# A change to a kernel

A Trainium2 kernel in raw Bass. Each change is traced through the code before it is run; then its result is given, and at the end why.

## The inputs

From the reference program:

~~~python
kernel_name = 'mk_adj_preln_d2_adj_r2_4a706d'
_drawn_inputs = setup_inputs
def setup_inputs(seed: int=0):
    np.random.seed(seed)
    _w = jnp.asarray
    def _rec_inputs():
        import jax
        import jax.numpy as jnp
        _gk = jax.random.key(seed)
        x = -0.0002928 + 1 * jax.random.normal(jax.random.fold_in(_gk, 1), (32, 256, 256), jnp.float32)
        _a = jax.random.bernoulli(jax.random.fold_in(_gk, 2), 0.015625, (32, 256, 256))
        _a = jnp.logical_or(_a, jnp.swapaxes(_a, -1, -2))
        _a = jnp.logical_or(_a, jnp.eye(256, dtype=bool))
        adj = _a.astype(jnp.int32)
        return (x, adj)
    x, adj = _rec_inputs()
    def _L0_gnn_setup():
        import jax, jax.numpy as jnp
        import numpy as np
        ALPHA = 0.2
        def _leaky(x):
            return jnp.where(x >= 0, x, ALPHA * x)
        key = jax.random.key(seed)
        k1, k2, k3, k4 = jax.random.split(key, 4)
        B, N, F_in, F_out = (4, 1024, 256, 256)
        h = jax.random.normal(k1, (B, N, F_in), dtype=jnp.float32)
        W = jax.random.normal(k2, (F_in, F_out), dtype=jnp.float32) * 0.05
        a = jax.random.normal(k3, (2 * F_out, 1), dtype=jnp.float32) * 0.05
        adj = jax.random.randint(k4, (B, N, N), 0, 2, dtype=jnp.int32)
        return {'h': h, 'W': W, 'a': a, 'adj': adj}
    _L0_gnn_all = _L0_gnn_setup()
    _L0_gnn_in = {k: v for k, v in _L0_gnn_all.items() if k in ('W', 'a')}
    del _L0_gnn_all
    def _L1_gnn_setup():
        import jax, jax.numpy as jnp
        import numpy as np
        B, N, H, NH = (8, 512, 256, 8)
        DK = H // NH
        key = jax.random.key(seed)
        ks = jax.random.split(key, 6)
        x = jax.random.normal(ks[0], (B, N, H), dtype=jnp.float32)
        adj = jax.random.randint(ks[1], (B, N, N), 0, 2, dtype=jnp.int32)
        adj = jnp.maximum(adj, jnp.eye(N, dtype=jnp.int32)[None])
        s = 1.0 / np.sqrt(H)
        Wq = jax.random.normal(ks[2], (H, H), dtype=jnp.float32) * s
        Wk = jax.random.normal(ks[3], (H, H), dtype=jnp.float32) * s
        Wv = jax.random.normal(ks[4], (H, H), dtype=jnp.float32) * s
        Wg = jax.random.normal(ks[5], (H, 2 * H), dtype=jnp.float32) * (1.0 / np.sqrt(2 * H))
        bg = jnp.zeros((H,), dtype=jnp.float32)
        return {'x': x, 'adj': adj, 'Wq': Wq, 'Wk': Wk, 'Wv': Wv, 'Wg': Wg, 'bg': bg}
    _L1_gnn_all = _L1_gnn_setup()
    _L1_gnn_in = {k: v for k, v in _L1_gnn_all.items() if k in ('Wq', 'Wk', 'Wv', 'Wg', 'bg')}
    del _L1_gnn_all
    return {'x': x, 'adj': adj, 'L0_gnn_W': _L0_gnn_in['W'], 'L0_gnn_a': _L0_gnn_in['a'], 'L1_gnn_Wq': _L1_gnn_in['Wq'], 'L1_gnn_Wk': _L1_gnn_in['Wk'], 'L1_gnn_Wv': _L1_gnn_in['Wv'], 'L1_gnn_Wg': _L1_gnn_in['Wg'], 'L1_gnn_bg': _L1_gnn_in['bg']}
def setup_inputs(seed=0):
    import zlib
    import numpy as np
    out = dict(_drawn_inputs(seed))
    spreads = {'L1_gnn_bg': (0.0, 0.539)}
    factors = {}
    for name, (base, spread) in spreads.items():
        noise = np.random.default_rng([zlib.crc32(name.encode()), seed]).standard_normal(out[name].shape)
        drawn = base * np.exp(spread * noise) if base else spread * noise
        out[name] = jnp.asarray(drawn.astype(out[name].dtype))
    for name, factor in factors.items():
        out[name] = (out[name] * factor).astype(out[name].dtype)
    return out
~~~

## The kernel

This version passes the check below. Parts that the changes do not touch are left out, as marked.

~~~python
import concourse.bass as bass
from concourse import mybir
from contextlib import ExitStack
def gnn_kernel(nc: bass.Bass, x, adj, w0, a0, wq, wk, wv, wg, bg, out):
    f32, f32r, bf16, i32 = mybir.dt.float32, mybir.dt.float32r, mybir.dt.bfloat16, mybir.dt.int32
    ALU = mybir.AluOpType
    ACT = mybir.ActivationFunctionType
    B, N, F = x.shape
    P = 128
    NH = 8
    DK = F // NH
    PAIRS = B // 2
    T = 2 * N // P
    NT = 2 * N
    FT = F // P
    HG = P // DK
    UN = 2 * NH
    NEG = -1e30
    BIG = 3e38
    SLOPE = 0.2
    EPS = 1e-5
    EMAX = 1e18
    SCALE = float(DK) ** -0.5
    KR = 3 * DK
    KM = KR + 2
    FIRST = 3
    HEADS = [g + HG * f for g in range(HG) for f in range(FT)]
    PTS = 6
# ... lines 29 to 32 left out
    with ctx:
        def sb(name, shape, dt):
            return ctx.enter_context(nc.sbuf_tensor(name, shape, dt))
        def sem(name):
            return ctx.enter_context(nc.semaphore(name))
        def sems(name, n):
            return [sem(f"{name}{k}") for k in range(n)]
# ... lines 40 to 47 left out
        nbg = sb("nbg", [P, FT], f32)
        eps = sb("eps", [P, 1], f32)
        tiny = sb("tiny", [1, 64], f32)
        X = sb("X", [P, T, F], f32)
        ADJ = sb("ADJ", [P, T, N], i32)
        CL = sb("CL", [P, T, N], bf16)
        CLT = sb("CLT", [P, T, N], bf16)
        M1 = [sb(f"M1_{k}", [P, T, N], bf16) for k in range(2)]
        MN = [sb(f"MN_{k}", [P, T, N], bf16) for k in range(2)]
        XN = sb("XN", [P, T, F], f32)
        HTh, HTl = sb("HTh", [P, FT, NT], f32r), sb("HTl", [P, FT, NT], f32r)
        WH = sb("WH", [P, T, F + 2], f32)
        E0 = sb("E0", [P, T, N], f32)
        OUT = sb("OUT", [P, T, F], f32)
        X1 = [sb(f"X1_{k}", [P, T, F], f32) for k in range(2)]
        H2h = [sb(f"H2h_{k}", [P, FT, NT], f32r) for k in range(2)]
        H2l = [sb(f"H2l_{k}", [P, FT, NT], f32r) for k in range(2)]
        PRK = sb("PRK", [P, FT, NT], f32)
        QS = [sb(f"QS_{k}", [P, NH, NT], f32r) for k in range(2)]
        KS = [sb(f"KS_{k}", [P, NH, NT], f32r) for k in range(2)]
        V = [sb(f"V_{k}", [P, T, F], f32) for k in range(2)]
        bst = sb("bst", [P, T, 6], f32)
        mv = sb("mv", [P, T, 2], f32)
        rstd = sb("rstd", [P, T], f32)
        mx0 = sb("mx0", [P, T], f32)
        nm0 = sb("nm0", [P, T], f32)
        nmr = sb("nmr", [P, T], f32)
# ... lines 75 to 77 left out
        NM = sb("NM", [P, T, NH], f32)
        MH, ML = sb("MH", [NH, N], f32r), sb("ML", [NH, N], f32r)
        PT = [sb(f"PT{k}", [P, 2 * N], f32) for k in range(PTS)]
        RI = sb("RI", [P, FT, N], f32)
        C = sb("C", [P, FT, NT], f32)
        Ch, Cl = sb("Ch", [P, FT, NT], f32r), sb("Cl", [P, FT, NT], f32r)
        D = sb("D", [P, FT, NT], f32)
        G = sb("G", [P, FT, NT], f32)
        PR = [[WH[:, :, :].rearrange("p t f -> p (t f)")[:, 0:FT * NT].rearrange("p (f n) -> p f n", f=FT),
               E0[:, :, :].rearrange("p (f t) n -> p f (t n)", f=FT)],
              [PRK[:, :, :], G[:, :, :]]]
        def bank(name):
            return ctx.enter_context(nc.psum_tensor(name, [P, 512], f32))
        G0, G1, S0, S1, T0, T1, BC, BR = [bank(n) for n in ("G0", "G1", "S0", "S1", "T0", "T1", "BC", "BR")]
        SB, TB = [S0, S1], [T0, T1]
        c_made, w_in, a_in, wa_made, w_tr, w_hi, w_lo, ks_ones, bg_neg = [
            sem(n) for n in ("c_made", "w_in", "a_in", "wa_made", "w_tr", "w_hi", "w_lo", "ks_ones", "bg_neg")]
        x_in, adj_in, out_done = sem("x_in"), sem("adj_in"), sem("out_done")
        stacked = [sems(n, HG) for n in ("q_stacked", "k_stacked")]
        max_in = sems("max_in", 2)
        ln_bst, ln_mv, ln_log, ln_rstd, ln_xn = [sems(n, 2) for n in ("ln_bst", "ln_mv", "ln_log", "ln_rstd", "ln_xn")]
        h_t, h_hi, h_lo = sems("h_t", 4), sems("h_hi", 4), sems("h_lo", 4)
        xn_sub, ln_nmr = sem("xn_sub"), sem("ln_nmr")
# ... lines 101 to 117 left out
        def count(pair, k=1, per=1):
            base, off = pair
            c = off * per + k
            if base is None:
                return c if off >= 0 else 0
            rows = base if per == 1 else base * per
            return rows + c if c else rows
        def of_unit(pair, u):
            return count(pair, u // 4 + 1, 4)
        held = [0]
        def hold(dve, pair):
            if pair[0] is not None:
                held[0] = (held[0] + 1) % 64
                dve.memset(tiny[:, held[0]:held[0] + 1], 0.0)
        def pipeline(eng, body):
            for n in range(FIRST):
                body((None, n), n % 2, n >= 0, n >= 1, n >= 2, True)
            with eng.Fori(FIRST, PAIRS - 2, 2) as i:
                for d in (0, 1):
                    body((i, d), (FIRST + d) % 2, True, True, True, True)
            for n in range(PAIRS - 1, PAIRS + 2):
                body((None, n), n % 2, n < PAIRS, n <= PAIRS, True, n + 1 < PAIRS)
        def following(pair):
            return pair[0], pair[1] + 1
        def prev(pair, n=1):
            return pair[0], pair[1] - n
        def pair_index(pair):
            base, off = pair
            return off if base is None else base + off if off else base
        block = ctx.enter_context(nc.Block())
        @block.sync
        def _(sp):
            stage = {"wq": XN[:, 0:2, :], "wk": XN[:, 2:4, :], "wv": E0[:, 0:2, :]}
            sp.dma_start(X[:, :, :], x_v[0]).then_inc(x_in, 16)
            sp.dma_start(ADJ[:, :, :], adj_v[0]).then_inc(adj_in, 16)
            sp.dma_start(WH[:, 0:2, 0:F], w0.rearrange("(f p) o -> p f o", p=P)).then_inc(a_in, 16)
            sp.dma_start(E0[:, 2:4, :], a0.rearrange("(j o) u -> u j o", j=2).broadcast_to([P, 2, F])).then_inc(a_in, 16)
            for name, w in (("wq", wq), ("wk", wk), ("wv", wv)):
                sp.dma_start(stage[name], w.rearrange("(f p) c -> p f c", p=P)).then_inc(w_in, 16)
            sp.dma_start(G[:, :, :], wg.rearrange("(f p) c -> p f c", p=P)).then_inc(w_in, 16)
            with nc.allow_non_contiguous_dma(reason="256 numbers, once"):
                sp.dma_start(rstd[:, 0:2], bg.rearrange("(f p) -> p f", p=P)).then_inc(a_in, 16)
            def maximum_rows(a, pair, par):
                sp.wait_ge(m_hi, count(pair, a + 1, 2))
                sp.dma_start(QS[par][KR:KR + 1, :, a * N:(a + 1) * N].bitcast(f32), MH[:, :].bitcast(f32)).then_inc(max_in[a], 16)
                sp.wait_ge(m_lo, count(pair, a + 1, 2))
                sp.dma_start(QS[par][KR + 1:KR + 2, :, a * N:(a + 1) * N].bitcast(f32), ML[:, :].bitcast(f32)).then_inc(max_in[a], 16)
            def stack(n, pair, par, between=None):
                dst, parts = ((QS, (0, 0, 1)), (KS, (0, 1, 0)))[n]
                sp.wait_ge(qk_hi, count(pair, 2 * n + 2, 4))
                sp.wait_ge(qk_lo, count(pair, 2 * n + 2, 4))
                for g in range(HG):
                    for j in range(3):
                        sp.dma_start(dst[par][j * DK:(j + 1) * DK, g:NH:HG, :].bitcast(f32),
                                     PR[n][parts[j]][g * DK:(g + 1) * DK, :, :]).then_inc(stacked[n][g], 16)
                    if g == 1 and between is not None:
                        maximum_rows(1, between, 1 - par)
            def body(i, par, A, Bs, Cs, more):
                b, c = prev(i), prev(i, 2)
                if A and more:
                    sp.wait_ge(adj_cut, count(i))
                    sp.wait_ge(mn_made, count(i))
                    sp.dma_start(ADJ[:, :, :], adj_v[pair_index(following(i))]).then_inc(adj_in, 16)
                if Bs:
                    maximum_rows(0, b, 1 - par)
                if Cs:
                    for h in range(2):
                        sp.wait_ge(fin, count(c, h + 1, 2))
                        sp.dma_start(out_v[pair_index(c)][:, 2 * h:2 * h + 2, :],
                                     OUT[:, 2 * h:2 * h + 2, :]).then_inc(out_done, 16)
                if A and more:
                    sp.wait_ge(x1_kept, count(i))
                    sp.wait_ge(ln_xn[1], count(i))
                    sp.dma_start(X[:, :, :], x_v[pair_index(following(i))]).then_inc(x_in, 16)
                if A:
                    stack(0, i, par, b if Bs else None)
                    stack(1, i, par)
                elif Bs:
                    maximum_rows(1, b, 1 - par)
            pipeline(sp, body)
            sp.wait_ge(out_done, 2 * 16 * PAIRS)
        @block.gpsimd
        def _(pool):
            pool.memset(ident[:, :], 0.0).then_inc(c_made, 1)
            pool.memset(identb[:, :], 0.0).then_inc(c_made, 1)
            pool.memset(ones[:, :], 1.0).then_inc(c_made, 1)
            pool.memset(eps[:, :], EPS).then_inc(c_made, 1)
            pool.wait_ge(c_made, 4)
            for m in (ident, identb):
                pool.affine_select(out=m[:, :], in_=m[:, :], compare_op=ALU.not_equal, fill=1.0, base=0,
                                   pattern=[[-1, P]], channel_multiplier=1).then_inc(c_made, 1)
            pool.wait_ge(w_tr, 5)
            def over(column, n):
                return column.broadcast_to([P, T, n])
            def normalise(pair):
                pool.wait_ge(ln_rstd[0], count(pair))
                pool.wait_ge(h_t[3], count(prev(pair)))
                pool.tensor_tensor(XN[:, :, :], X[:, :, :], over(mv[:, :, 0:1], F), ALU.subtract).then_inc(xn_sub, 1)
                pool.wait_ge(xn_sub, count(pair))
                pool.tensor_tensor(XN[:, :, :], XN[:, :, :], over(rstd[:, :].rearrange("p (t u) -> p t u", u=1), F),
                                   ALU.mult).then_inc(ln_xn[0], 1)
            def c_low(a, pair):
                s = slice(a * N, (a + 1) * N)
                pool.wait_ge(c_hi, count(pair, a + 1, 2))
                pool.tensor_tensor(Cl[:, :, s], C[:, :, s], Ch[:, :, s].bitcast(f32), ALU.subtract).then_inc(c_lo, 1)
            def difference(a, pair, par):
                s = slice(a * N, (a + 1) * N)
                if a == 0:
                    pool.wait_ge(r_t, count(prev(pair), 2, 2))
                pool.tensor_tensor(D[:, :, s], H2h[par][:, :, s].bitcast(f32), C[:, :, s], ALU.subtract).then_inc(d_sub, 1)
                pool.wait_ge(d_sub, count(pair, a + 1, 2))
                pool.tensor_tensor(D[:, :, s], D[:, :, s], H2l[par][:, :, s].bitcast(f32), ALU.add).then_inc(d_made, 1)
            def body(i, par, A, Bs, Cs, more):
                b, c = prev(i), prev(i, 2)
                if Cs:
                    c_low(1, c)
                if A:
                    for a in range(2):
                        pool.wait_ge(e0_rinv, count(i, a + 1, 2))
                        pool.tensor_tensor(WH[:, 2 * a:2 * a + 2, 0:F], WH[:, 2 * a:2 * a + 2, 0:F],
                                           ri0[:, 2 * a:2 * a + 2].rearrange("p (t u) -> p t u", u=1).broadcast_to([P, 2, F]),
                                           ALU.mult).then_inc(wh_norm, 1)
                if Cs:
                    difference(1, c, par)
                if A:
                    for h in range(2):
                        pool.wait_ge(hp_x, count(i, h + 1, 2))
                        s = slice(2 * h, 2 * h + 2)
                        pool.tensor_tensor(X[:, s, :], X[:, s, :], XN[:, s, :], ALU.add).then_inc(x1_made, 1)
                    if more:
                        normalise(following(i))
                if Bs:
                    c_low(0, b)
                    difference(0, b, 1 - par)
            normalise((None, 0))
            pipeline(pool, body)
        @block.scalar
        def _(act):
            act.preload_act_table_set("natural_log_exp_and_others")
            act.wait_ge(c_made, 6)
            srcs = [(S0, wqh), (S1, wkh), (T0, wvh)]
            for n, (ps, dst) in enumerate(srcs):
                act.wait_ge(w_tr, n + 1)
                act.activation(dst[:, :, :].rearrange("p f o -> p (f o)"), ps[:, :], ACT.Copy).then_inc(w_hi, 1)
            for n, ps in enumerate((BC, BR)):
                act.wait_ge(w_tr, 4 + n)
                act.activation(wgh[:, 2 * n:2 * n + 2, :].rearrange("p f o -> p (f o)"), ps[:, :], ACT.Copy).then_inc(w_hi, 1)
            act.wait_ge(wa_made, 4)
            act.activation(w0h[:, :, :], WH[:, 0:2, :], ACT.Copy).then_inc(w_hi, 1)
            act.wait_ge(bg_neg, 1)
            def inv_std(k, pair):
                act.wait_ge(ln_mv[k], count(pair))
                act.activation(rstd[:, :], mv[:, :, 1], ACT.Ln, bias=eps[:, 0:1]).then_inc(ln_log[k], 1)
                act.wait_ge(ln_log[k], count(pair))
                act.activation(rstd[:, :], rstd[:, :], ACT.Exp, scale=-0.5).then_inc(ln_rstd[k], 1)
            def relu_hi(layer, f, pair, dst):
                act.wait_ge(h_t[2 * layer + f], count(pair))
                act.activation(dst[:, f, :], (G0, G1)[f][:, :], ACT.Relu).then_inc(h_hi[2 * layer + f], 1)
            def exps(u, pair):
                act.wait_ge(st_mm[u % 4], of_unit(pair, u))
                if u >= PTS:
                    act.wait_ge(pv_mm, count(pair, (u - PTS) // 4 + 1, 4))
                else:
                    act.wait_ge(pv_mm, count(prev(pair), (max(w for w in range(UN) if w % PTS == u)) // 4 + 1, 4))
                act.activation(PT[u % PTS][:, :], TB[u % 2][:, :], ACT.Exp, scale=SCALE).then_inc(p_exp[u % 4], 1)
            def inv_sum(a, pair):
                act.wait_ge(pv_mm, count(pair, 2 * a + 2, 4))
                act.wait_ge(c_out, count(pair if a else prev(pair), 1 if a else 2, 2))
                act.activation(RI[:, :, :].rearrange("p f n -> p (f n)"), BR[:, :], ACT.Ln).then_inc(r_log, 1)
                act.wait_ge(r_log, count(pair, a + 1, 2))
                act.activation(RI[:, :, :], RI[:, :, :], ACT.Exp, scale=-1.0).then_inc(r_inv, 1)
            def c_high(a, pair):
                act.wait_ge(c_out, count(pair, a + 1, 2))
                act.activation(Ch[:, :, a * N:(a + 1) * N], C[:, :, a * N:(a + 1) * N], ACT.Copy).then_inc(c_hi, 1)
            def gate_exp(o, pair):
                act.wait_ge(z_mm, count(pair, o + 1, 2))
                act.activation(G[:, o, :], (BC, BR)[o][:, :], ACT.Exp, bias=nbg[:, o:o + 1], scale=-1.0).then_inc(z_exp, 1)
            def gate_log(o, pair):
                act.wait_ge(g_cut, count(pair, o + 1, 2))
                act.activation(G[:, o, :], G[:, o, :], ACT.Ln).then_inc(g_log, 1)
            def gate_inv(o, pair):
                act.wait_ge(g_log, count(pair, o + 1, 2))
                act.activation(G[:, o, :], G[:, o, :], ACT.Exp, scale=-1.0).then_inc(g_made, 1)
            def column_mask(t, pair):
                act.wait_ge(wh_out, count(pair, t + 1, 4))
                act.activation(E0[:, t, :], E0[:, t, :], ACT.Identity, bias=WH[:, t, F + 1:F + 2]).then_inc(e0_add, 1)
            def column_exps(a, pair):
                act.wait_ge(e0_leaky, count(pair, a + 1, 2))
# ... lines 306 to 308 left out
            def value_out(n, pair, par):
                act.wait_ge(v_mm, count(pair, n + 1, 2))
                act.activation(V[par][:, 2 * n:2 * n + 2, :].rearrange("p t f -> p (t f)"), (G0, G1)[n][:, :], ACT.Copy).then_inc(v_out, 1)
            def qk_high(n, pair):
                act.wait_ge(qk_mm, count(pair, n + 1, 4))
                act.activation(PR[n // 2][0][:, n % 2, :].bitcast(f32r), (G0, G1)[n % 2][:, :], ACT.Copy).then_inc(qk_hi, 1)
            def product_out(t, pair):
                act.wait_ge(wh_mm, count(pair, t + 1, 4))
                if t == 0:
                    for g in range(HG):
                        act.wait_ge(stacked[0][g], count(prev(pair), 48, 48))
                act.activation(WH[:, t, :], (G1, G0)[t % 2][:, 0:F + 2], ACT.Copy).then_inc(wh_out, 1)
            def body(i, par, A, Bs, Cs, more):
                b, c = prev(i), prev(i, 2)
                if Bs:
                    value_out(0, b, 1 - par)
                    value_out(1, b, 1 - par)
                for n in range(8):
                    if Cs:
                        exps(NH + n, c)
                        if n == 1:
                            c_high(0, c)
                    if A and n in (1, 2):
                        relu_hi(0, n - 1, i, HTh)
                    if A and n == 4:
                        act.wait_ge(adj_t, count(i))
                        act.wait_ge(m1_made, count(b))
# ... lines 336 to 362 left out
                if A:
                    for h in range(2):
                        act.wait_ge(hp_mm, count(i, h + 1, 2))
                        act.activation(XN[:, 2 * h:2 * h + 2, :].rearrange("p t f -> p (t f)"), (G0, G1)[h][:, :], ACT.Relu,
                                       scale=1.0 - SLOPE).then_inc(hp_relu, 1)
                if Bs:
                    exps(0, b)
                    exps(1, b)
                    exps(2, b)
                    exps(3, b)
                if A:
                    inv_std(1, i)
                    act.wait_ge(ln_nmr, count(i))
                    for t in range(T):
                        last = act.activation(XN[:, t, :], X[:, t, :], ACT.Identity, bias=nmr[:, t:t + 1], scale=rstd[:, t:t + 1])
                    last.then_inc(ln_xn[1], 1)
                    relu_hi(1, 0, i, H2h[par])
                    relu_hi(1, 1, i, H2h[par])
                if Bs:
                    exps(4, b)
                    exps(5, b)
                for n in range(4):
                    if A:
                        qk_high(n, i)
                    if Bs and n < 2:
                        exps(6 + n, b)
                    if n == 3 and more:
                        inv_std(0, following(i))
                if Bs:
                    inv_sum(0, b)
            inv_std(0, (None, 0))
            pipeline(act, body)
        @block.vector
        def _(dve):
            for k in range(2):
                last = dve.memset(KS[k][KR:KM, :, :].bitcast(f32), 1.0)
            last.then_inc(ks_ones, 1)
            dve.wait_ge(a_in, 48)
            for j in range(2):
                for f in range(FT):
                    dve.tensor_tensor_reduce(out=C[:, j, f * F:(f + 1) * F], in0=WH[:, f, 0:F], in1=E0[:, 2 + j, :], scale=1.0, scalar=0.0,
                                             op0=ALU.mult, op1=ALU.add, accum_out=WH[:, f, F + j:F + j + 1]).then_inc(wa_made, 1)
            dve.tensor_scalar(nbg[:, :], rstd[:, 0:2], -1.0, None, ALU.mult).then_inc(bg_neg, 1)
            for n, (ps, hi, lo) in enumerate(((S0, wqh, wql), (S1, wkh, wkl), (T0, wvh, wvl))):
                dve.wait_ge(w_hi, n + 1)
                dve.tensor_tensor(lo[:, :, :].rearrange("p f o -> p (f o)"), ps[:, :],
                                  hi[:, :, :].rearrange("p f o -> p (f o)").bitcast(f32), ALU.subtract).then_inc(w_lo, 1)
            for n, ps in enumerate((BC, BR)):
                dve.wait_ge(w_hi, 4 + n)
                dve.tensor_tensor(wgl[:, 2 * n:2 * n + 2, :].rearrange("p f o -> p (f o)"), ps[:, :],
                                  wgh[:, 2 * n:2 * n + 2, :].rearrange("p f o -> p (f o)").bitcast(f32), ALU.subtract).then_inc(w_lo, 1)
            dve.wait_ge(w_hi, 6)
            dve.wait_ge(wa_made, 4)
            dve.tensor_tensor(w0l[:, :, :], WH[:, 0:2, :], w0h[:, :, :].bitcast(f32), ALU.subtract).then_inc(w_lo, 1)
            dve.wait_ge(bg_neg, 1)
            def stats(k, src, pair, tiles):
                for t in tiles:
                    last = dve.bn_stats(bst[:, t, :], src[:, t, :])
                if t < T - 1:
                    return
                last.then_inc(ln_bst[k], 1)
                dve.wait_ge(ln_bst[k], count(pair))
                dve.wait_ge(ln_xn[1 - k], count(pair if k else prev(pair)))
                hold(dve, pair)
                for t in range(T):
                    last = dve.bn_aggr(mv[:, t, :], bst[:, t, :])
                last.then_inc(ln_mv[k], 1)
            def relu_lo(layer, pair, dst, hi):
                for f in range(FT):
                    dve.wait_ge(h_hi[2 * layer + f], count(pair))
                    dve.scalar_tensor_tensor(out=dst[:, f, :], in0=(G0, G1)[f][:, :], scalar=0.0, in1=hi[:, f, :].bitcast(f32),
                                             op0=ALU.max, op1=ALU.subtract).then_inc(h_lo[2 * layer + f], 1)
            def qk_low(n, pair):
                dve.wait_ge(qk_hi, count(pair, n + 1, 4))
                dve.tensor_tensor(PR[n // 2][1][:, n % 2, :].bitcast(f32r), (G0, G1)[n % 2][:, :],
                                  PR[n // 2][0][:, n % 2, :], ALU.subtract).then_inc(qk_lo, 1)
            def score_max(u, pair, par):
                a, h = u // NH, HEADS[u % NH]
                if u == 0:
                    dve.wait_ge(s_mm[u % 4], of_unit(pair, u))
                    dve.wait_ge(m_t, count(prev(pair), 2, 2))
                    hold(dve, pair)
                else:
                    dve.wait_ge(s_mm[u % 4], of_unit(pair, u))
                    hold(dve, pair)
                for t in range(2):
                    ps = SB[u % 2][:, t * N:(t + 1) * N]
                    last = dve.tensor_tensor_reduce(out=ps, in0=ps, in1=MN[par][:, 2 * a + t, :],
                                                    scale=-1.0, scalar=BIG, op0=ALU.add, op1=ALU.min,
                                                    accum_out=NM[:, 2 * a + t, h:h + 1])
                last.then_inc(s_max[u % 4], 1)
            def max_parts(a, pair, ps):
                dve.wait_ge(m_t, count(pair, a + 1, 2))
                dve.wait_ge(max_in[1 - a], count(pair if a else prev(pair), 32, 32))
                dve.tensor_copy(MH[:, :], ps[0:NH, 0:N]).then_inc(m_hi, 1)
                dve.wait_ge(m_hi, count(pair, a + 1, 2))
                dve.tensor_tensor(ML[:, :], ps[0:NH, 0:N], MH[:, :].bitcast(f32), ALU.subtract).then_inc(m_lo, 1)
            def attention_out(a, pair):
                dve.wait_ge(r_inv, count(pair, a + 1, 2))
                if a == 0:
                    dve.wait_ge(z_mm, count(prev(pair), 2, 2))
                    dve.wait_ge(r_made, count(prev(pair), 2, 2))
                    dve.wait_ge(c_lo, count(prev(pair), 2, 2))
                dve.tensor_tensor(C[:, :, a * N:(a + 1) * N], BC[:, :].rearrange("p (f n) -> p f n", f=FT), RI[:, :, :],
                                  ALU.mult).then_inc(c_out, 1)
            def gate_cut(o, pair):
                dve.wait_ge(z_exp, count(pair, o + 1, 2))
                dve.tensor_scalar(G[:, o, :], G[:, o, :], EMAX, 1.0, ALU.min, ALU.add).then_inc(g_cut, 1)
# ... lines 471 to 474 left out
            def mix_sum(o, pair):
                dve.wait_ge(gd_made, count(pair, o + 1, 2))
                dve.tensor_tensor(D[:, o, :], D[:, o, :], C[:, o, :], ALU.add).then_inc(r_made, 1)
            def output(h, pair, par):
                dve.wait_ge(r_t, count(pair, h + 1, 2))
                if h == 0:
                    dve.wait_ge(out_done, count(prev(pair), 32, 32))
                dve.tensor_tensor(OUT[:, 2 * h:2 * h + 2, :].rearrange("p t f -> p (t f)"), (G0, G1)[h][:, :],
                                  X1[par][:, 2 * h:2 * h + 2, :].rearrange("p t f -> p (t f)"), ALU.add).then_inc(fin, 1)
# ... lines 484 to 491 left out
            def body(i, par, A, Bs, Cs, more):
# ... lines 493 to 557 left out
                    dve.wait_ge(x1_made, count(i, 1, 2))
                    stats(1, X, i, (0, 1))
                    dve.wait_ge(x1_made, count(i, 2, 2))
                    stats(1, X, i, (2, 3))
                if Cs:
                    mix_sum(0, c)
                if A:
                    dve.wait_ge(ln_rstd[1], count(i))
                    dve.scalar_tensor_tensor(out=nmr[:, :], in0=mv[:, :, 0], scalar=-1.0, in1=rstd[:, :], op0=ALU.mult,
                                             op1=ALU.mult).then_inc(ln_nmr, 1)
                if Cs:
                    mix_sum(1, c)
                if Bs:
                    score_max(NH + 1, b, bp)
                    score_max(NH + 2, b, bp)
                if Cs:
                    output(0, c, par)
                    output(1, c, par)
                if Bs:
                    score_max(NH + 3, b, bp)
                if A:
                    dve.wait_ge(fin, count(c, 2, 2))
                    dve.tensor_copy(X1[par][:, :, :], X[:, :, :]).then_inc(x1_kept, 1)
                    relu_lo(1, i, H2l[par], H2h[par])
                if Bs:
                    score_max(NH + 4, b, bp)
                    score_max(NH + 5, b, bp)
                if A:
                    qk_low(0, i)
                if Bs:
                    score_max(NH + 6, b, bp)
                if more:
                    dve.wait_ge(x_in, count(following(i), 16, 16))
                    stats(0, X, following(i), (0, 1))
                if A:
                    qk_low(1, i)
                if Bs:
# ... lines 595 to 600 left out
                    max_parts(1, b, S0)
                if A:
                    qk_low(3, i)
                    dve.tensor_scalar(M1[par][:, :, :], CLT[:, :, :], 0.0, NEG, ALU.is_equal, ALU.mult).then_inc(m1_made, 1)
                if Bs:
                    attention_out(0, b)
            dve.wait_ge(x_in, 16)
            stats(0, X, (None, 0), range(T))
            pipeline(dve, body)
        @block.tensor
        def _(pe):
            pe.wait_ge(c_made, 6)
            srcs = ((16, S0, XN[:, 0:2, :]), (32, S1, XN[:, 2:4, :]), (48, T0, E0[:, 0:2, :]),
                    (64, BC, G[:, :, 0:F]), (64, BR, G[:, :, F:2 * F]))
            pe.wait_ge(w_in, 64)
            for _, ps, src in srcs:
                for f in range(FT):
                    for o in range(FT):
                        last = pe.transpose(ps[:, f * F + o * P:f * F + (o + 1) * P], src[:, o, f * P:(f + 1) * P], ident[:, :])
                last.then_inc(w_tr, 1)
            pe.wait_ge(w_lo, 6)
            pe.wait_ge(ks_ones, 1)
            def split(ps, tiles, first, end, late=3, only=None):
                orders = (((0, 2), (1, 2)), ((0, 3),)) if late == 3 else (((0, 2), (0, 3)), ((1, 2),))
                for n, products_ in enumerate(orders):
                    if only is None or only == n:
                        for k, tile in enumerate(tiles):
                            for m, (l, r) in enumerate(products_):
                                last = pe.matmul(ps, tile[l], tile[r], start=first and n + k + m == 0,
                                                 stop=end and n == 1 and k == len(tiles) - 1)
                return last
            def feature_transposes(layer, f, ps):
                for t in range(T):
                    last = pe.transpose(ps[:, t * P:(t + 1) * P], XN[:, t, f * P:(f + 1) * P], ident[:, :])
                last.then_inc(h_t[2 * layer + f], 1)
            def scores(u, pair, par):
                a, h = u // NH, HEADS[u % NH]
                if u < NH and u % 2 == 0:
                    pe.wait_ge(stacked[0][h % HG], count(pair, 48, 48))
                    pe.wait_ge(stacked[1][h % HG], count(pair, 48, 48))
                if u % NH == 0:
                    pe.wait_ge(m_lo, count(pair if u else prev(pair), 1 if u else 2, 2))
                if u >= 2:
                    pe.wait_ge(s_max[(u - 2) % 4], of_unit(pair, u - 2))
                else:
                    pe.wait_ge(s_max[(UN + u - 2) % 4], of_unit(prev(pair), UN + u - 2))
                for t in range(2):
                    last = pe.matmul(SB[u % 2][:, t * N:(t + 1) * N], QS[par][0:KR, h, a * N + t * P:a * N + (t + 1) * P],
                                     KS[par][0:KR, h, a * N:(a + 1) * N], start=True, stop=True)
                last.then_inc(s_mm[u % 4], 1)
            def scores_t(u, pair, par):
                a, h = u // NH, u % NH
                if h == 0:
                    pe.wait_ge(max_in[a], count(pair, 32, 32))
                    pe.wait_ge(m1_made, count(pair))
                if u >= 2:
                    pe.wait_ge(p_exp[(u - 2) % 4], of_unit(pair, u - 2))
                else:
                    pe.wait_ge(p_exp[(UN + u - 2) % 4], of_unit(prev(pair), UN + u - 2))
                ps = TB[u % 2]
                pe.matmul(ps[:, :], identb[:, :], M1[par][:, 2 * a:2 * a + 2, :].rearrange("p t n -> p (t n)"),
                          start=True, stop=False)
                for t in range(2):
                    last = pe.matmul(ps[:, t * N:(t + 1) * N], KS[par][0:KM, h, a * N + t * P:a * N + (t + 1) * P],
                                     QS[par][0:KM, h, a * N:(a + 1) * N], start=False, stop=(t == 1))
                last.then_inc(st_mm[u % 4], 1)
            def weighted(g, pair, par):
                a, o = g // 2, g % 2
                if o == 0:
                    if a == 0:
                        pe.wait_ge(z_exp, count(prev(pair), 2, 2))
                    else:
                        pe.wait_ge(c_out, count(pair, 1, 2))
                for rhs_ones in (False, True):
                    ps = BR if rhs_ones else BC
                    for t in range(2):
                        for k in range(HG):
                            u = 4 * g + k
                            if t == 0 and not rhs_ones:
                                pe.wait_ge(p_exp[u % 4], of_unit(pair, u))
                            lhs = ones[:, :] if rhs_ones else V[par][:, 2 * a + t, o * P + k * DK:o * P + (k + 1) * DK]
                            last = pe.matmul(ps[k * DK:(k + 1) * DK, o * N:(o + 1) * N], lhs, PT[u % PTS][:, t * N:(t + 1) * N],
                                             start=(t == 0), stop=(t == 1))
                last.then_inc(pv_mm, 1)
            def max_transposes(a, pair):
                for u in range(NH * a + 4, NH * a + NH):
                    pe.wait_ge(s_max[u % 4], of_unit(pair, u))
                for t in range(2):
                    last = pe.transpose(S0[0:NH, t * P:(t + 1) * P], NM[:, 2 * a + t, :], ident[:, :])
                last.then_inc(m_t, 1)
            def gate(o, half, par, only=None):
                hi, lo = (H2h[par], H2l[par]) if half == "x" else (Ch, Cl)
                k = FT if half == "x" else 0
                return split((BC, BR)[o][:, :], [(wgh[:, f + k, o * P:(o + 1) * P], wgl[:, f + k, o * P:(o + 1) * P],
                                                  hi[:, f, :], lo[:, f, :]) for f in range(FT)],
                             half == "x", half == "c", only=only)
# ... lines 697 to 707 left out
            def qk_product(n, pair, par):
                ps, o = (G0, G1)[n % 2], n % 2
                if n < 2:
                    pe.wait_ge(h_lo[2 + n], count(pair))
                else:
                    pe.wait_ge(qk_lo, count(pair, n - 1, 4))
                wh_, wl_ = ((wqh, wql), (wkh, wkl))[n // 2]
                tiles = [(wh_[:, f, o * P:(o + 1) * P], wl_[:, f, o * P:(o + 1) * P], H2h[par][:, f, :], H2l[par][:, f, :])
                         for f in range(FT)]
                split(ps[:, :], tiles, True, True, only=0)
                if n == 0:
                    pe.wait_ge(h_lo[3], count(pair))
                split(ps[:, :], tiles, True, True, only=1).then_inc(qk_mm, 1)
# ... lines 721 to 733 left out
            def body(i, par, A, Bs, Cs, more):
# ... lines 735 to 780 left out
                        last = pe.transpose(G1[:, t * P:(t + 1) * P], WH[:, t, F:F + 1].broadcast_to([P, P]), ident[:, :])
                    last.then_inc(sib_t, 1)
                if Cs:
                    pe.wait_ge(c_out, count(c, 2, 2))
                    gate(0, "x", par)
                    gate(1, "x", par)
                    pe.wait_ge(c_hi, count(c, 2, 2))
                    gate(0, "c", par, only=0)
                    pe.wait_ge(c_lo, count(c, 2, 2))
                    gate(0, "c", par, only=1).then_inc(z_mm, 1)
                if Bs:
                    scores(5, b, bp)
                    scores(6, b, bp)
                if Cs:
                    gate(1, "c", par, only=0)
                if Bs:
                    scores(7, b, bp)
                if Cs:
# ... lines 799 to 806 left out
                if Bs:
                    scores(NH, b, bp)
                    scores(NH + 1, b, bp)
                    scores_t(0, b, bp)
                    scores_t(1, b, bp)
                    scores_t(2, b, bp)
                    scores_t(3, b, bp)
                    scores(NH + 2, b, bp)
                    pe.wait_ge(v_out, count(b, 2, 2))
                    weighted(0, b, bp)
                if Cs:
                    pe.wait_ge(r_made, count(c, 2, 2))
                    for h in range(2):
                        if A:
                            pe.wait_ge(hp_x, count(i, h + 1, 2))
# ... lines 822 to 824 left out
                if A:
                    pe.wait_ge(ln_xn[1], count(i))
                    for f in range(FT):
                        pe.wait_ge(hp_x, count(i, f + 1, 2))
                        pe.wait_ge(fin, count(c, f + 1, 2))
                        feature_transposes(1, f, (G0, G1)[f])
                if Bs:
                    for n in range(4, 6):
                        scores_t(n, b, bp)
                        scores(NH + n, b, bp)
                for n in range(4):
                    if A and n == 0:
                        pe.wait_ge(h_hi[2], count(i))
                        pe.wait_ge(h_hi[3], count(i))
                    if A:
                        qk_product(n, i, par)
                    if Bs:
                        if n < 2:
                            scores_t(6 + n, b, bp)
                            scores(NH + 6 + n, b, bp)
                        elif n == 3:
                            max_transposes(1, b)
                            weighted(1, b, bp)
            pipeline(pe, body)
_INS = ["x", "adj", "L0_gnn_W", "L0_gnn_a", "L1_gnn_Wq", "L1_gnn_Wk", "L1_gnn_Wv", "L1_gnn_Wg", "L1_gnn_bg"]
def kernel(**inputs):
# ... lines 851 to 856 left out
    for name in _INS:
        a = _np.ascontiguousarray(inputs[name])
        arrays[f"in_{name}"] = a
        args.append(nc.dram_tensor(f"in_{name}", a.shape, _mybir.dt.from_np(a.dtype), kind="ExternalInput").ap())
    shape = inputs["x"].shape
    args.append(nc.dram_tensor("out_dram", shape, _mybir.dt.from_np(_np.dtype("float32")), kind="ExternalOutput").ap())
# ... lines 863 to 866 left out
~~~

## The check

Each version is built for the chip and then run in the instruction-level simulator with its race detector on. The run must end, and the outputs must be finite and agree with the reference within bounds. A version can fail by a data race, a semaphore race, a deadlock, NaN or inf, wrong values, a read of memory that it has not written, or a refusal by the build. The simulator fills memory that was never written with NaN and refuses most reads of bytes that still belong to an earlier tile. The race detector takes semaphore waits and drains, with what follows from them, as order. Queue order serves between TensorE's matmuls and transposes, except in the row-tile case below; on another engine it does not order a compute instruction's write after an earlier compute instruction's read, whatever the distance. It also counts as data races, when nothing orders them, two engines on one PSUM bank and 32-partition quadrant, reads included; two matmuls from different row tiles of one tiling mode into one bank and quadrant; and two Pool instructions in which different Q7 cores both read or both write the same 16 partitions, the cores being counted from each operand's start partition. A wait on an engine's compute instruction covers its earlier compute instructions. Most reads of SBUF or PSUM bytes last written under another tensor's name are refused, padding included.

## Change 1, to the kernel above

~~~diff
--- before.py
+++ after.py
@@ -90,8 +90,9 @@
             return ctx.enter_context(nc.psum_tensor(name, [P, 512], f32))
         G0, G1, S0, S1, T0, T1, BC, BR = [bank(n) for n in ("G0", "G1", "S0", "S1", "T0", "T1", "BC", "BR")]
         SB, TB = [S0, S1], [T0, T1]
-        c_made, w_in, a_in, wa_made, w_tr, w_hi, w_lo, ks_ones, bg_neg = [
-            sem(n) for n in ("c_made", "w_in", "a_in", "wa_made", "w_tr", "w_hi", "w_lo", "ks_ones", "bg_neg")]
+        c_made, a_in, wa_made, w_tr, w_hi, w_lo, ks_ones, bg_neg = [
+            sem(n) for n in ("c_made", "a_in", "wa_made", "w_tr", "w_hi", "w_lo", "ks_ones", "bg_neg")]
+        w_in = sems("w_in", 4)
         x_in, adj_in, out_done = sem("x_in"), sem("adj_in"), sem("out_done")
         stacked = [sems(n, HG) for n in ("q_stacked", "k_stacked")]
         max_in = sems("max_in", 2)
@@ -147,21 +148,21 @@
         block = ctx.enter_context(nc.Block())
         @block.sync
         def _(sp):
-            stage = {"wq": XN[:, 0:2, :], "wk": XN[:, 2:4, :], "wv": E0[:, 0:2, :]}
+            stage = {"wq": D[:, 0, :], "wk": D[:, 1, :], "wv": E0[:, 0:2, :].rearrange("p f c -> p (f c)")}
             sp.dma_start(X[:, :, :], x_v[0]).then_inc(x_in, 16)
             sp.dma_start(ADJ[:, :, :], adj_v[0]).then_inc(adj_in, 16)
             sp.dma_start(WH[:, 0:2, 0:F], w0.rearrange("(f p) o -> p f o", p=P)).then_inc(a_in, 16)
             sp.dma_start(E0[:, 2:4, :], a0.rearrange("(j o) u -> u j o", j=2).broadcast_to([P, 2, F])).then_inc(a_in, 16)
-            for name, w in (("wq", wq), ("wk", wk), ("wv", wv)):
-                sp.dma_start(stage[name], w.rearrange("(f p) c -> p f c", p=P)).then_inc(w_in, 16)
-            sp.dma_start(G[:, :, :], wg.rearrange("(f p) c -> p f c", p=P)).then_inc(w_in, 16)
             with nc.allow_non_contiguous_dma(reason="256 numbers, once"):
-                sp.dma_start(rstd[:, 0:2], bg.rearrange("(f p) -> p f", p=P)).then_inc(a_in, 16)
+                sp.dma_start(nmr[:, 0:2], bg.rearrange("(f p) -> p f", p=P)).then_inc(a_in, 16)
             def maximum_rows(a, pair, par):
                 sp.wait_ge(m_hi, count(pair, a + 1, 2))
                 sp.dma_start(QS[par][KR:KR + 1, :, a * N:(a + 1) * N].bitcast(f32), MH[:, :].bitcast(f32)).then_inc(max_in[a], 16)
                 sp.wait_ge(m_lo, count(pair, a + 1, 2))
                 sp.dma_start(QS[par][KR + 1:KR + 2, :, a * N:(a + 1) * N].bitcast(f32), ML[:, :].bitcast(f32)).then_inc(max_in[a], 16)
+            for n, (name, w) in enumerate((("wq", wq), ("wk", wk), ("wv", wv))):
+                sp.dma_start(stage[name].rearrange("p (f c) -> p f c", f=FT), w.rearrange("(f p) c -> p f c", p=P)).then_inc(w_in[n], 16)
+            sp.dma_start(G[:, :, :], wg.rearrange("(f p) c -> p f c", p=P)).then_inc(w_in[3], 16)
             def stack(n, pair, par, between=None):
                 dst, parts = ((QS, (0, 0, 1)), (KS, (0, 1, 0)))[n]
                 sp.wait_ge(qk_hi, count(pair, 2 * n + 2, 4))
@@ -206,7 +207,10 @@
             for m in (ident, identb):
                 pool.affine_select(out=m[:, :], in_=m[:, :], compare_op=ALU.not_equal, fill=1.0, base=0,
                                    pattern=[[-1, P]], channel_multiplier=1).then_inc(c_made, 1)
-            pool.wait_ge(w_tr, 5)
+            pool.wait_ge(c_made, 6)
+            for k in range(2):
+                pool.memset(KS[k][KR:KM, :, :].bitcast(f32), 1.0).then_inc(ks_ones, 1)
+            pool.wait_ge(ks_ones, 2)
             def over(column, n):
                 return column.broadcast_to([P, T, n])
             def normalise(pair):
@@ -255,6 +259,12 @@
         def _(act):
             act.preload_act_table_set("natural_log_exp_and_others")
             act.wait_ge(c_made, 6)
+            def inv_std(k, pair):
+                act.wait_ge(ln_mv[k], count(pair))
+                act.activation(rstd[:, :], mv[:, :, 1], ACT.Ln, bias=eps[:, 0:1]).then_inc(ln_log[k], 1)
+                act.wait_ge(ln_log[k], count(pair))
+                act.activation(rstd[:, :], rstd[:, :], ACT.Exp, scale=-0.5).then_inc(ln_rstd[k], 1)
+            inv_std(0, (None, 0))
             srcs = [(S0, wqh), (S1, wkh), (T0, wvh)]
             for n, (ps, dst) in enumerate(srcs):
                 act.wait_ge(w_tr, n + 1)
@@ -265,11 +275,6 @@
             act.wait_ge(wa_made, 4)
             act.activation(w0h[:, :, :], WH[:, 0:2, :], ACT.Copy).then_inc(w_hi, 1)
             act.wait_ge(bg_neg, 1)
-            def inv_std(k, pair):
-                act.wait_ge(ln_mv[k], count(pair))
-                act.activation(rstd[:, :], mv[:, :, 1], ACT.Ln, bias=eps[:, 0:1]).then_inc(ln_log[k], 1)
-                act.wait_ge(ln_log[k], count(pair))
-                act.activation(rstd[:, :], rstd[:, :], ACT.Exp, scale=-0.5).then_inc(ln_rstd[k], 1)
             def relu_hi(layer, f, pair, dst):
                 act.wait_ge(h_t[2 * layer + f], count(pair))
                 act.activation(dst[:, f, :], (G0, G1)[f][:, :], ACT.Relu).then_inc(h_hi[2 * layer + f], 1)
@@ -326,7 +331,7 @@
                 for n in range(8):
                     if Cs:
                         exps(NH + n, c)
-                        if n == 1:
+                        if n == 4:
                             c_high(0, c)
                     if A and n in (1, 2):
                         relu_hi(0, n - 1, i, HTh)
@@ -370,6 +375,7 @@
                     exps(1, b)
                     exps(2, b)
                     exps(3, b)
+                    exps(4, b)
                 if A:
                     inv_std(1, i)
                     act.wait_ge(ln_nmr, count(i))
@@ -379,7 +385,6 @@
                     relu_hi(1, 0, i, H2h[par])
                     relu_hi(1, 1, i, H2h[par])
                 if Bs:
-                    exps(4, b)
                     exps(5, b)
                 for n in range(4):
                     if A:
@@ -390,19 +395,29 @@
                         inv_std(0, following(i))
                 if Bs:
                     inv_sum(0, b)
-            inv_std(0, (None, 0))
             pipeline(act, body)
         @block.vector
         def _(dve):
-            for k in range(2):
-                last = dve.memset(KS[k][KR:KM, :, :].bitcast(f32), 1.0)
-            last.then_inc(ks_ones, 1)
+            def stats(k, src, pair, tiles):
+                for t in tiles:
+                    last = dve.bn_stats(bst[:, t, :], src[:, t, :])
+                if t < T - 1:
+                    return
+                last.then_inc(ln_bst[k], 1)
+                dve.wait_ge(ln_bst[k], count(pair))
+                dve.wait_ge(ln_xn[1 - k], count(pair if k else prev(pair)))
+                hold(dve, pair)
+                for t in range(T):
+                    last = dve.bn_aggr(mv[:, t, :], bst[:, t, :])
+                last.then_inc(ln_mv[k], 1)
+            dve.wait_ge(x_in, 16)
+            stats(0, X, (None, 0), range(T))
             dve.wait_ge(a_in, 48)
             for j in range(2):
                 for f in range(FT):
                     dve.tensor_tensor_reduce(out=C[:, j, f * F:(f + 1) * F], in0=WH[:, f, 0:F], in1=E0[:, 2 + j, :], scale=1.0, scalar=0.0,
                                              op0=ALU.mult, op1=ALU.add, accum_out=WH[:, f, F + j:F + j + 1]).then_inc(wa_made, 1)
-            dve.tensor_scalar(nbg[:, :], rstd[:, 0:2], -1.0, None, ALU.mult).then_inc(bg_neg, 1)
+            dve.tensor_scalar(nbg[:, :], nmr[:, 0:2], -1.0, None, ALU.mult).then_inc(bg_neg, 1)
             for n, (ps, hi, lo) in enumerate(((S0, wqh, wql), (S1, wkh, wkl), (T0, wvh, wvl))):
                 dve.wait_ge(w_hi, n + 1)
                 dve.tensor_tensor(lo[:, :, :].rearrange("p f o -> p (f o)"), ps[:, :],
@@ -415,18 +430,6 @@
             dve.wait_ge(wa_made, 4)
             dve.tensor_tensor(w0l[:, :, :], WH[:, 0:2, :], w0h[:, :, :].bitcast(f32), ALU.subtract).then_inc(w_lo, 1)
             dve.wait_ge(bg_neg, 1)
-            def stats(k, src, pair, tiles):
-                for t in tiles:
-                    last = dve.bn_stats(bst[:, t, :], src[:, t, :])
-                if t < T - 1:
-                    return
-                last.then_inc(ln_bst[k], 1)
-                dve.wait_ge(ln_bst[k], count(pair))
-                dve.wait_ge(ln_xn[1 - k], count(pair if k else prev(pair)))
-                hold(dve, pair)
-                for t in range(T):
-                    last = dve.bn_aggr(mv[:, t, :], bst[:, t, :])
-                last.then_inc(ln_mv[k], 1)
             def relu_lo(layer, pair, dst, hi):
                 for f in range(FT):
                     dve.wait_ge(h_hi[2 * layer + f], count(pair))
@@ -561,30 +564,32 @@
                     stats(1, X, i, (2, 3))
                 if Cs:
                     mix_sum(0, c)
+                if Cs:
+                    mix_sum(1, c)
                 if A:
                     dve.wait_ge(ln_rstd[1], count(i))
                     dve.scalar_tensor_tensor(out=nmr[:, :], in0=mv[:, :, 0], scalar=-1.0, in1=rstd[:, :], op0=ALU.mult,
                                              op1=ALU.mult).then_inc(ln_nmr, 1)
-                if Cs:
-                    mix_sum(1, c)
                 if Bs:
                     score_max(NH + 1, b, bp)
-                    score_max(NH + 2, b, bp)
                 if Cs:
                     output(0, c, par)
                     output(1, c, par)
                 if Bs:
+                    score_max(NH + 2, b, bp)
+                if A:
+                    relu_lo(1, i, H2l[par], H2h[par])
+                if Bs:
                     score_max(NH + 3, b, bp)
                 if A:
                     dve.wait_ge(fin, count(c, 2, 2))
                     dve.tensor_copy(X1[par][:, :, :], X[:, :, :]).then_inc(x1_kept, 1)
-                    relu_lo(1, i, H2l[par], H2h[par])
                 if Bs:
                     score_max(NH + 4, b, bp)
+                if A:
+                    qk_low(0, i)
+                if Bs:
                     score_max(NH + 5, b, bp)
-                if A:
-                    qk_low(0, i)
-                if Bs:
                     score_max(NH + 6, b, bp)
                 if more:
                     dve.wait_ge(x_in, count(following(i), 16, 16))
@@ -604,22 +609,20 @@
                     dve.tensor_scalar(M1[par][:, :, :], CLT[:, :, :], 0.0, NEG, ALU.is_equal, ALU.mult).then_inc(m1_made, 1)
                 if Bs:
                     attention_out(0, b)
-            dve.wait_ge(x_in, 16)
-            stats(0, X, (None, 0), range(T))
             pipeline(dve, body)
         @block.tensor
         def _(pe):
             pe.wait_ge(c_made, 6)
-            srcs = ((16, S0, XN[:, 0:2, :]), (32, S1, XN[:, 2:4, :]), (48, T0, E0[:, 0:2, :]),
-                    (64, BC, G[:, :, 0:F]), (64, BR, G[:, :, F:2 * F]))
-            pe.wait_ge(w_in, 64)
-            for _, ps, src in srcs:
+            srcs = ((0, S0, D[:, 0, :].rearrange("p (f c) -> p f c", f=FT)), (1, S1, D[:, 1, :].rearrange("p (f c) -> p f c", f=FT)),
+                    (2, T0, E0[:, 0:2, :]), (3, BC, G[:, :, 0:F]), (3, BR, G[:, :, F:2 * F]))
+            for n, ps, src in srcs:
+                pe.wait_ge(w_in[n], 16)
                 for f in range(FT):
                     for o in range(FT):
                         last = pe.transpose(ps[:, f * F + o * P:f * F + (o + 1) * P], src[:, o, f * P:(f + 1) * P], ident[:, :])
                 last.then_inc(w_tr, 1)
             pe.wait_ge(w_lo, 6)
-            pe.wait_ge(ks_ones, 1)
+            pe.wait_ge(ks_ones, 2)
             def split(ps, tiles, first, end, late=3, only=None):
                 orders = (((0, 2), (1, 2)), ((0, 3),)) if late == 3 else (((0, 2), (0, 3)), ((1, 2),))
                 for n, products_ in enumerate(orders):
@@ -784,12 +787,14 @@
                     pe.wait_ge(c_out, count(c, 2, 2))
                     gate(0, "x", par)
                     gate(1, "x", par)
+                if Bs:
+                    scores(5, b, bp)
+                if Cs:
                     pe.wait_ge(c_hi, count(c, 2, 2))
                     gate(0, "c", par, only=0)
                     pe.wait_ge(c_lo, count(c, 2, 2))
                     gate(0, "c", par, only=1).then_inc(z_mm, 1)
                 if Bs:
-                    scores(5, b, bp)
                     scores(6, b, bp)
                 if Cs:
                     gate(1, "c", par, only=0)
@@ -812,6 +817,7 @@
                     scores_t(2, b, bp)
                     scores_t(3, b, bp)
                     scores(NH + 2, b, bp)
+                    scores_t(4, b, bp)
                     pe.wait_ge(v_out, count(b, 2, 2))
                     weighted(0, b, bp)
                 if Cs:
@@ -829,9 +835,8 @@
                         pe.wait_ge(fin, count(c, f + 1, 2))
                         feature_transposes(1, f, (G0, G1)[f])
                 if Bs:
-                    for n in range(4, 6):
-                        scores_t(n, b, bp)
-                        scores(NH + n, b, bp)
+                    scores(NH + 4, b, bp)
+                    scores_t(5, b, bp)
                 for n in range(4):
                     if A and n == 0:
                         pe.wait_ge(h_hi[2], count(i))
@@ -839,9 +844,13 @@
                     if A:
                         qk_product(n, i, par)
                     if Bs:
-                        if n < 2:
-                            scores_t(6 + n, b, bp)
-                            scores(NH + 6 + n, b, bp)
+                        if n == 0:
+                            scores(NH + 5, b, bp)
+                            scores_t(6, b, bp)
+                            scores(NH + 6, b, bp)
+                        elif n == 1:
+                            scores_t(7, b, bp)
+                            scores(NH + 7, b, bp)
                         elif n == 3:
                             max_transposes(1, b)
                             weighted(1, b, bp)
~~~

### Trace

1. Hunks in order.
 - `w_in` becomes four semaphores.
 - SP stages wq and wk in `D[:, 0/1, :]`, wv in `E0[:, 0:2]`, and bg in `nmr[:, 0:2]` instead of `rstd`.
 - Pool drops `wait_ge(w_tr, 5)`, waits `c_made` 6, writes the `KS` ones rows and waits `ks_ones` 2.
 - ACT runs `inv_std(0)` of pair 0 first, `c_high(0, c)` moves from n==1 to n==4, and `exps(4, b)` moves ahead of `inv_std(1, i)`.
 - DVE runs first `stats` early. `mix_sum(1)`, `score_max(NH+2)`, `relu_lo(1)` and `qk_low(0)` move.
 - PE waits per weight, `scores(5)` moves before the `c_hi` wait, `scores_t(4)` goes before `weighted(0)`, and the late units are redistributed.

2. Staging shapes. `D` is [128, 2, 512] f32, so `D[:, 0, :]` holds 512 = 2*256 values and "p (f c) -> p f c" gives [128, 2, 256]. The E0 half is contiguous, so flattening and splitting it gives the same bytes. Each weight has its own semaphore with one DMA of 16. G is read twice after `w_in[3]` reaches 16. PE reads complete data under the names D, E0 and G.

3. Does anything overwrite the staging early? D's first other writer is Pool `difference(0, pair 0)`, which follows `c_low` and its `c_hi` wait. That comes from `c_out`, then `r_inv`, then `pv_mm`, all after PE's setup transposes. DVE reaches its body only after `w_hi` 6, which implies `w_tr` 5, so E0[:, 0:2] has been read. ACT does too, by its own `w_tr` waits. Closed.

4. Removed Pool wait on `w_tr` 5. It protected XN, which held wq and wk. XN now holds no weight. `normalise((None, 0))` waits `ln_rstd[0]` 1. ACT sets that after `ln_mv[0]`, and DVE sets that after `x_in` 16. X, mv and rstd are therefore ready for Pool.

5. Ones rows. `KS[k][96:98]` is written by Pool with operands starting at partition 96. The Trainium skill's GPSIMD page says consecutive Pool instructions are no barrier between Q7 cores. Counted from the start partition, a small operand at 96 uses core 0, while a full-height memset uses core 6 there. `pool.wait_ge(c_made, 6)` before (4 memsets plus 2 selects) and `pool.wait_ge(ks_ones, 2)` after separate them from full-height neighbours. The two memsets use the same core. PE waits `ks_ones` 2, and the stack DMAs write rows 0 to 95 only. Closed.

6. bg in `nmr`. `a_in` reaches 48 from three DMAs, so 48 means all of them. DVE reads `nmr` into `nbg`, increments `bg_neg` and waits on it before its body writes `nmr`. Since `rstd` no longer stages bg, the early ACT write hits nothing. `eps` is covered by ACT's `c_made` 6.

7. Early stats and ACT deadlock? DVE needs only `x_in`, then its own `ln_bst[0]` 1 and `ln_xn[1]` with count(prev) = 0. ACT `inv_std` needs `ln_mv[0]` 1. Neither depends on weights. The number of `hold` calls is unchanged, and `hold` emits nothing for pair[0] None.

8. `c_high(0, c)` after `exps(12, c)`. It reads C columns 0:256, while the a=1 write takes 256:512. The next a=0 write comes at the end of the DVE body. `c_hi` keeps its order 0 then 1 if the second call is in the omitted ACT lines. Pool's `c_low(0)` waits longer, but `normalise(following(i))` was already issued before it. Unit 12 needs `pv_mm` 2, given by `weighted(1)` in the previous body. The printed lines give no cycle.

9. `exps(4, b)`. PE `scores_t(4)` needs `p_exp` of unit 2, which ACT has passed. PT[4] waits for the previous pair's third group (unit 10). The PE neighbour before it, `scores(NH+2)`, needs `s_max` of unit 8. `score_max(NH)` is not in the printed DVE part, which starts at NH+1, so it belongs to the omitted lines before it. Then `inv_std(1)` releases DVE's `ln_rstd[1]` wait.

10. DVE order with Cs. `mix_sum(1)` needs `gd_made` 2, whose producer is omitted (mix_product). It no longer sits behind `ln_rstd[1]`, so `r_made` 2 arrives earlier. PE writes the results, `output` raises `fin`, and only then does DVE do unit 10. `scores(NH+3)` needs unit 9, before the outputs. `scores(NH+4)` needs unit 10, and it follows the `fin` wait. No cycle.

11. `relu_lo(1, i)` before unit 11. It needs `h_hi[2]` and `h_hi[3]`, from `feature_transposes(1)`, which need `ln_xn[1]` and `fin`. DVE has issued `ln_nmr` and both outputs. Does writing `H2l[par]` race with reads of pair c? Pool's difference and PE's x gates are both behind `r_t` 2, which `output` waited for. `X1[par]` is still written after `wait_ge(fin, ...)`, and X is reloaded only after `x1_kept`.

12. Late units on PE: scores 12, t5, product 0, scores 13 (needs 11), t6 (p_exp 4), scores 14 (needs 12), product 1, t7 (p_exp 5), scores 15 (needs 13), product 2 (qk_lo 1). DVE: 11, copy, 12, `qk_low(0)`, 13, 14, `x_in`, `qk_low(1)`. ACT: 5, high 0, 6, high 1, 7. Walking these together, each wait meets an increment issued earlier. `exps(6)` and `exps(7)` need `pv_mm` 1, from `weighted(0)`. Banks alternate with waits on u-2, so S0, S1, T0 and T1 are safe.

13. Ends of the pipeline. At n=0 `fin` counts to 0 and only the A parts run. At n=PAIRS the Bs parts still pair `scores_t(4)` with `exps(4)`, and scores 13 to 15 lie in loop trips that do not need A. At n=PAIRS+1 only the Cs parts run. All 16 units are issued once.

14. `scores(5)` before `c_hi` and `z_mm` 1. It now needs `s_max` of unit 3 before the first gate finishes. If DVE waited for `z_exp` 1 before unit 3 there would be a cycle. That DVE order is in the omitted body lines. S1 is a different bank from BC and BR, so the open accumulation is untouched.

15. Weighing: no fault appears in the printed lines. The riskiest new access is Pool's write to KS at partition 96 between full-height operations, closed by the `c_made` 6 and `ks_ones` 2 waits. A remaining doubt is the hidden DVE order around unit 3 and the later `c_high(0)`, which could only produce a deadlock. The forecast is a pass.

Verdict before the run: it passes the check (chance of passing: 83 in 100).

### Result

The version passed the check.

## Why change 1 passed

A near version failed with a data race:

~~~text
RaceCondition: Serialization hazard (Pool instruction with Q7 core 0 writing SBUF partitions 96-111 then Pool instruction with Q7 core 6 writing SBUF partitions 96-111): the earlier instruction is Pool instruction #13 and engine Pool is only synchronized with Pool instructions through #11 when the current instruction issues; two Q7 cores both reading, or both writing, the same 16 SBUF partitions at the same time can corrupt data and hang the Pool engine (seen on trn2 hardware). Make the Pool engine wait for the earlier instruction's completion before it issues the current one.
Earlier instruction:
[cut]
~~~

From that version to this one:

~~~diff
--- before.py
+++ after.py
@@ -211,4 +211,5 @@
             for k in range(2):
                 pool.memset(KS[k][KR:KM, :, :].bitcast(f32), 1.0).then_inc(ks_ones, 1)
+            pool.wait_ge(ks_ones, 2)
             def over(column, n):
                 return column.broadcast_to([P, T, n])
@@ -586,8 +587,8 @@
                 if Bs:
                     score_max(NH + 4, b, bp)
+                if A:
+                    qk_low(0, i)
+                if Bs:
                     score_max(NH + 5, b, bp)
-                if A:
-                    qk_low(0, i)
-                if Bs:
                     score_max(NH + 6, b, bp)
                 if more:
@@ -837,5 +838,4 @@
                     scores(NH + 4, b, bp)
                     scores_t(5, b, bp)
-                    scores(NH + 5, b, bp)
                 for n in range(4):
                     if A and n == 0:
@@ -845,7 +845,11 @@
                         qk_product(n, i, par)
                     if Bs:
-                        if n < 2:
-                            scores_t(6 + n, b, bp)
-                            scores(NH + 6 + n, b, bp)
+                        if n == 0:
+                            scores(NH + 5, b, bp)
+                            scores_t(6, b, bp)
+                            scores(NH + 6, b, bp)
+                        elif n == 1:
+                            scores_t(7, b, bp)
+                            scores(NH + 7, b, bp)
                         elif n == 3:
                             max_transposes(1, b)
~~~

The change moves the ones rows of `KS` from DVE to Pool: `pool.memset(KS[k][KR:KM, :, :].bitcast(f32), 1.0)`, with `KR` = 96 and `KM` = 98. By the check's rule, cores are counted from the operand's start partition, so core 0 writes partitions 96 and 97. The next Pool instruction, the subtract in `normalise((None, 0))`, writes all 128 partitions of `XN`, and there core 6 serves 96 to 111. `pool.wait_ge(ks_ones, 2)` stands between them and covers both memsets.

The near version lacks that line. Its message names core 0 writing 96-111, then core 6 writing 96-111, with Pool synchronized only through #11 when #13 is the earlier instruction. The pair is likely the second memset and that subtract, since the wait on `ln_rstd[0]` orders X, `mv` and `rstd` but not the memsets. On the other side, `pool.wait_ge(c_made, 6)` separates the full-height selects from the memsets.

In the version before the change DVE wrote these rows, so Pool had no operand starting at 96 there. The rule comes from the check's text and the message. The Trainium skill's GPSIMD reference adds that consecutive Pool instructions are no barrier between cores. The other three hunks reorder DVE and PE work and are not what the message concerns.

On a chip. No chip run of this version is shown, and a pass in the simulator leaves that open.

The trace in hindsight. The forecast was right. Step 5 decided it: it set core 0 at start 96 against core 6 of a full-height operand and closed both sides with `c_made` 6 and `ks_ones` 2, the second being the line the near version lacks. Recounting gives the same values: `pv_mm` 2 for unit 12, group 3 for unit 10, `s_max` of unit 3 for `scores(5)`. 

Steps 8, 10, 13 and 14 rest partly on left-out lines: the second `c_high` call, the `gd_made` and `r_t` producers, `scores(NH+3)`, the early DVE order. The pass settles for the simulator the doubt in steps 14 and 15: neither `scores(5)` before the `c_hi` wait nor the later `c_high(0)` deadlocks.

To carry over. When a change moves a write at a nonzero start partition onto Pool, count the Q7 cores from that start and check that Pool waits for completion between it and each full-height Pool instruction next to it, before and after.
